# Seed increments and scratch columns in the Vector prologue, and the Scalar warm-up activation, of a hand-synchronised gated SSM plus MoE kernel

A Trainium2 kernel in raw Bass, reviewed for correctness before it was run.

## The reference

~~~python
import numpy as np
import jax
import jax.numpy as jnp
def _softmax(x, axis=-1):
    return jax.nn.softmax(x, axis=axis)
def _gelu(x):
    return jax.nn.gelu(x, approximate=True)
def _silu(x):
    return jax.nn.silu(x)
def _sigmoid(x):
    return jax.nn.sigmoid(x)
def _layernorm(x, axis=-1, eps=1e-05):
    m = jnp.mean(x, axis=axis, keepdims=True)
    v = jnp.var(x, axis=axis, keepdims=True)
    return (x - m) / jnp.sqrt(v + eps)
def _scatter_add(tgt, idx, src, axis=0):
    return tgt.at[idx].add(src)
def _segment_sum(src, seg, n):
    return jax.ops.segment_sum(src, seg, n)
kernel_name = 'mk_flamingo_gated_d1_seqx_r4_d407d1'
def setup_inputs(seed: int=0):
    np.random.seed(seed)
    _w = jnp.asarray
    def _rec_inputs():
        import jax
        import jax.numpy as jnp
        _rk = jax.random.key(seed)
        x = 4.136e-05 + 0.9999 * jax.random.normal(jax.random.fold_in(_rk, 1), (4, 512, 512), jnp.float32)
        _lenS = 512 - jax.random.randint(jax.random.fold_in(_rk, 7), (4,), 0, max(1, 512 // 4) + 1, jnp.int32)
        _lenS2 = 512 - jax.random.randint(jax.random.fold_in(_rk, 8), (4,), 0, max(1, 512 // 4) + 1, jnp.int32)
        _ctx_1024P = jax.random.normal(jax.random.fold_in(_rk, 11), (4, 16, 256), jnp.float32)
        _ctx_1024c = jax.random.dirichlet(jax.random.fold_in(_rk, 511), 0.3 * jnp.ones((16,), jnp.float32), (4, 512))
        _ctx_1024t = jnp.einsum('bsk,bkd->bsd', _ctx_1024c, _ctx_1024P)
        _ctx_1024t = _ctx_1024t * jax.lax.rsqrt(jnp.mean(jnp.square(_ctx_1024t)) + 1e-12) * 0.953939
        ctx_1024 = -0.000292821 + 1.00034 * (_ctx_1024t + 0.3 * jax.random.normal(jax.random.fold_in(_rk, 611), (4, 512, 256), jnp.float32))
        _g = jax.random.normal(jax.random.fold_in(_rk, 9001), (2, 1), jnp.float32)
        _g = jnp.sign(_g) * jnp.maximum(jnp.abs(_g), 1.0) + (_g == 0) * 1.0
        g_xattn = _g[0]
        g_ffn = _g[1]
        return (x, ctx_1024, g_xattn, g_ffn)
    x, ctx_1024, g_xattn, g_ffn = _rec_inputs()
    def _L0_xattn_setup():
        import jax, jax.numpy as jnp
        import numpy as np
        import math
        B, L, DM = (2, 512, 256)
        DS, DC, EXP = (16, 4, 2)
        DI = EXP * DM
        DR = math.ceil(DM / 16)
        DT_MIN, DT_MAX, DT_FLOOR = (0.001, 0.1, 0.0001)
        def _ssm_forward(hidden_states, z, in_proj_w, conv_w, conv_b, x_proj_w, dt_proj_w, dt_proj_b, A_log, D):
            b = hidden_states.shape[0]
            x = jnp.einsum('ed,bld->bel', in_proj_w, hidden_states)
            xp = jnp.pad(x, ((0, 0), (0, 0), (DC - 1, 0)))
            xc = jax.lax.conv_general_dilated(xp, conv_w[:, None, :], window_strides=(1,), padding='VALID', dimension_numbers=('NCH', 'OIH', 'NCH'), feature_group_count=DI)
            u = jax.nn.silu(xc + conv_b[None, :, None])
            x_dbl = jnp.einsum('ke,bel->bkl', x_proj_w, u)
            dt_lo = x_dbl[:, :DR]
            Bm = x_dbl[:, DR:DR + DS]
            Cm = x_dbl[:, DR + DS:]
            delta = jax.nn.softplus(jnp.einsum('er,brl->bel', dt_proj_w, dt_lo) + dt_proj_b[None, :, None])
            A = -jnp.exp(A_log)
            def step(state, xs):
                d_t, B_t, C_t, u_t = xs
                dA = jnp.exp(d_t[..., None] * A)
                state = state * dA + (d_t * u_t)[..., None] * B_t[:, None, :]
                y_t = jnp.einsum('ben,bn->be', state, C_t)
                return (state, y_t)
            xs = (jnp.moveaxis(delta, -1, 0), jnp.moveaxis(Bm, -1, 0), jnp.moveaxis(Cm, -1, 0), jnp.moveaxis(u, -1, 0))
            state0 = jnp.zeros((b, DI, DS), delta.dtype)
            _, ys = jax.lax.scan(step, state0, xs)
            y = jnp.moveaxis(ys, 0, -1)
            y = y + D[None, :, None] * u
            y = y * jax.nn.silu(z)
            return jnp.swapaxes(y, 1, 2)
        key = jax.random.key(seed)
        ks = jax.random.split(key, 8)
        hidden_states = jax.random.normal(ks[0], (B, L, DM), jnp.float32)
        z = jax.random.normal(ks[1], (B, DI, L), jnp.float32)
        in_proj_w = jax.random.normal(ks[2], (DI, DM), jnp.float32) * DM ** (-0.5)
        conv_w = jax.random.normal(ks[3], (DI, DC), jnp.float32) * DC ** (-0.5)
        conv_b = jnp.zeros((DI,), jnp.float32)
        x_proj_w = jax.random.normal(ks[4], (DR + 2 * DS, DI), jnp.float32) * DI ** (-0.5)
        dt_std = DR ** (-0.5)
        dt_proj_w = jax.random.uniform(ks[5], (DI, DR), jnp.float32, -dt_std, dt_std)
        dt = jnp.exp(jax.random.uniform(ks[6], (DI,), jnp.float32) * (math.log(DT_MAX) - math.log(DT_MIN)) + math.log(DT_MIN))
        dt = jnp.clip(dt, DT_FLOOR)
        dt_proj_b = dt + jnp.log(-jnp.expm1(-dt))
        A_log = jnp.log(jnp.broadcast_to(jnp.arange(1, DS + 1, dtype=jnp.float32), (DI, DS)))
        D = jnp.ones((DI,), jnp.float32)
        return dict(hidden_states=hidden_states, z=z, in_proj_w=in_proj_w, conv_w=conv_w, conv_b=conv_b, x_proj_w=x_proj_w, dt_proj_w=dt_proj_w, dt_proj_b=dt_proj_b, A_log=A_log, D=D)
    _L0_xattn_all = _L0_xattn_setup()
    _L0_xattn_in = {k: v for k, v in _L0_xattn_all.items() if k in ('in_proj_w', 'conv_w', 'conv_b', 'x_proj_w', 'dt_proj_w', 'dt_proj_b', 'A_log', 'D')}
    del _L0_xattn_all
    def _L0_ffn_setup():
        import jax, jax.numpy as jnp
        import numpy as np
        E = 8
        TOP_K = 2
        H = 512
        I_MOE = 352
        I_SH = 1408
        B, S = (2, 512)
        def _moe_forward(hidden_states, router_weight, gate_up_proj, down_proj, sh_gate_w, sh_up_w, sh_down_w, shared_gate_w):
            b, s, h = hidden_states.shape
            x = hidden_states.reshape(-1, h)
            shared = jnp.einsum('ti,hi->th', jax.nn.silu(x @ sh_gate_w.T) * (x @ sh_up_w.T), sh_down_w)
            logits = x @ router_weight.T
            probs = jax.nn.softmax(logits.astype(jnp.float32), axis=-1)
            top_v, top_i = jax.lax.top_k(probs, TOP_K)
            top_v = top_v / top_v.sum(axis=-1, keepdims=True)
            combine = (jax.nn.one_hot(top_i, E, dtype=top_v.dtype) * top_v[..., None]).sum(axis=1)
            out = jnp.zeros_like(x)
            for e in range(E):
                gu = x @ gate_up_proj[e].T
                gate, up = (gu[:, :I_MOE], gu[:, I_MOE:])
                cur = jax.nn.silu(gate) * up @ down_proj[e].T
                out = out + cur * combine[:, e:e + 1]
            out = out + jax.nn.sigmoid(x @ shared_gate_w.T) * shared
            return out.reshape(b, s, h)
        key = jax.random.key(seed)
        ks = jax.random.split(key, 8)
        scale = 0.02
        return {'hidden_states': jax.random.normal(ks[0], (B, S, H), dtype=jnp.float32), 'router_weight': jax.random.normal(ks[1], (E, H), dtype=jnp.float32) * scale, 'gate_up_proj': jax.random.normal(ks[2], (E, 2 * I_MOE, H), dtype=jnp.float32) * scale, 'down_proj': jax.random.normal(ks[3], (E, H, I_MOE), dtype=jnp.float32) * scale, 'sh_gate_w': jax.random.normal(ks[4], (I_SH, H), dtype=jnp.float32) * scale, 'sh_up_w': jax.random.normal(ks[5], (I_SH, H), dtype=jnp.float32) * scale, 'sh_down_w': jax.random.normal(ks[6], (H, I_SH), dtype=jnp.float32) * scale, 'shared_gate_w': jax.random.normal(ks[7], (1, H), dtype=jnp.float32) * scale}
    _L0_ffn_all = _L0_ffn_setup()
    _L0_ffn_in = {k: v for k, v in _L0_ffn_all.items() if k in ('router_weight', 'gate_up_proj', 'down_proj', 'sh_gate_w', 'sh_up_w', 'sh_down_w', 'shared_gate_w')}
    del _L0_ffn_all
    return {'x': x, 'ctx_1024': ctx_1024, 'g_xattn': g_xattn, 'g_ffn': g_ffn, 'L0_xattn_in_proj_w': _L0_xattn_in['in_proj_w'], 'L0_xattn_conv_w': _L0_xattn_in['conv_w'], 'L0_xattn_conv_b': _L0_xattn_in['conv_b'], 'L0_xattn_x_proj_w': _L0_xattn_in['x_proj_w'], 'L0_xattn_dt_proj_w': _L0_xattn_in['dt_proj_w'], 'L0_xattn_dt_proj_b': _L0_xattn_in['dt_proj_b'], 'L0_xattn_A_log': _L0_xattn_in['A_log'], 'L0_xattn_D': _L0_xattn_in['D'], 'L0_ffn_router_weight': _L0_ffn_in['router_weight'], 'L0_ffn_gate_up_proj': _L0_ffn_in['gate_up_proj'], 'L0_ffn_down_proj': _L0_ffn_in['down_proj'], 'L0_ffn_sh_gate_w': _L0_ffn_in['sh_gate_w'], 'L0_ffn_sh_up_w': _L0_ffn_in['sh_up_w'], 'L0_ffn_sh_down_w': _L0_ffn_in['sh_down_w'], 'L0_ffn_shared_gate_w': _L0_ffn_in['shared_gate_w']}
def reference(x, ctx_1024, g_xattn, g_ffn, L0_xattn_in_proj_w, L0_xattn_conv_w, L0_xattn_conv_b, L0_xattn_x_proj_w, L0_xattn_dt_proj_w, L0_xattn_dt_proj_b, L0_xattn_A_log, L0_xattn_D, L0_ffn_router_weight, L0_ffn_gate_up_proj, L0_ffn_down_proj, L0_ffn_sh_gate_w, L0_ffn_sh_up_w, L0_ffn_sh_down_w, L0_ffn_shared_gate_w):
    import jax
    import jax.numpy as jnp
    def _L0_xattn_ref(hidden_states, z, in_proj_w, conv_w, conv_b, x_proj_w, dt_proj_w, dt_proj_b, A_log, D):
        import jax, jax.numpy as jnp
        import numpy as np
        import math
        B, L, DM = (2, 512, 256)
        DS, DC, EXP = (16, 4, 2)
        DI = EXP * DM
        DR = math.ceil(DM / 16)
        DT_MIN, DT_MAX, DT_FLOOR = (0.001, 0.1, 0.0001)
        def _ssm_forward(hidden_states, z, in_proj_w, conv_w, conv_b, x_proj_w, dt_proj_w, dt_proj_b, A_log, D):
            b = hidden_states.shape[0]
            x = jnp.einsum('ed,bld->bel', in_proj_w, hidden_states)
            xp = jnp.pad(x, ((0, 0), (0, 0), (DC - 1, 0)))
            xc = jax.lax.conv_general_dilated(xp, conv_w[:, None, :], window_strides=(1,), padding='VALID', dimension_numbers=('NCH', 'OIH', 'NCH'), feature_group_count=DI)
            u = jax.nn.silu(xc + conv_b[None, :, None])
            x_dbl = jnp.einsum('ke,bel->bkl', x_proj_w, u)
            dt_lo = x_dbl[:, :DR]
            Bm = x_dbl[:, DR:DR + DS]
            Cm = x_dbl[:, DR + DS:]
            delta = jax.nn.softplus(jnp.einsum('er,brl->bel', dt_proj_w, dt_lo) + dt_proj_b[None, :, None])
            A = -jnp.exp(A_log)
            def step(state, xs):
                d_t, B_t, C_t, u_t = xs
                dA = jnp.exp(d_t[..., None] * A)
                state = state * dA + (d_t * u_t)[..., None] * B_t[:, None, :]
                y_t = jnp.einsum('ben,bn->be', state, C_t)
                return (state, y_t)
            xs = (jnp.moveaxis(delta, -1, 0), jnp.moveaxis(Bm, -1, 0), jnp.moveaxis(Cm, -1, 0), jnp.moveaxis(u, -1, 0))
            state0 = jnp.zeros((b, DI, DS), delta.dtype)
            _, ys = jax.lax.scan(step, state0, xs)
            y = jnp.moveaxis(ys, 0, -1)
            y = y + D[None, :, None] * u
            y = y * jax.nn.silu(z)
            return jnp.swapaxes(y, 1, 2)
        return _ssm_forward(hidden_states, z, in_proj_w, conv_w, conv_b, x_proj_w, dt_proj_w, dt_proj_b, A_log, D)
    def _L0_ffn_ref(hidden_states, router_weight, gate_up_proj, down_proj, sh_gate_w, sh_up_w, sh_down_w, shared_gate_w):
        import jax, jax.numpy as jnp
        import numpy as np
        E = 8
        TOP_K = 2
        H = 512
        I_MOE = 352
        I_SH = 1408
        B, S = (2, 512)
        def _moe_forward(hidden_states, router_weight, gate_up_proj, down_proj, sh_gate_w, sh_up_w, sh_down_w, shared_gate_w):
            b, s, h = hidden_states.shape
            x = hidden_states.reshape(-1, h)
            shared = jnp.einsum('ti,hi->th', jax.nn.silu(x @ sh_gate_w.T) * (x @ sh_up_w.T), sh_down_w)
            logits = x @ router_weight.T
            probs = jax.nn.softmax(logits.astype(jnp.float32), axis=-1)
            top_v, top_i = jax.lax.top_k(probs, TOP_K)
            top_v = top_v / top_v.sum(axis=-1, keepdims=True)
            combine = (jax.nn.one_hot(top_i, E, dtype=top_v.dtype) * top_v[..., None]).sum(axis=1)
            out = jnp.zeros_like(x)
            for e in range(E):
                gu = x @ gate_up_proj[e].T
                gate, up = (gu[:, :I_MOE], gu[:, I_MOE:])
                cur = jax.nn.silu(gate) * up @ down_proj[e].T
                out = out + cur * combine[:, e:e + 1]
            out = out + jax.nn.sigmoid(x @ shared_gate_w.T) * shared
            return out.reshape(b, s, h)
        return _moe_forward(hidden_states, router_weight, gate_up_proj, down_proj, sh_gate_w, sh_up_w, sh_down_w, shared_gate_w)
    x = x + jnp.tanh(g_xattn[0]) * _L0_xattn_ref(ctx_1024, _layernorm(x, axis=-1), L0_xattn_in_proj_w, L0_xattn_conv_w, L0_xattn_conv_b, L0_xattn_x_proj_w, L0_xattn_dt_proj_w, L0_xattn_dt_proj_b, L0_xattn_A_log, L0_xattn_D)
    x = x + jnp.tanh(g_ffn[0]) * _L0_ffn_ref(_layernorm(x, axis=-1), L0_ffn_router_weight, L0_ffn_gate_up_proj, L0_ffn_down_proj, L0_ffn_sh_gate_w, L0_ffn_sh_up_w, L0_ffn_sh_down_w, L0_ffn_shared_gate_w)
    return x
_drawn_inputs = setup_inputs
def setup_inputs(seed=0):
    import zlib
    import numpy as np
    out = dict(_drawn_inputs(seed))
    spreads = {'L0_xattn_conv_b': (0.0, 0.277), 'L0_xattn_D': (1.0, 0.2)}
    factors = {'L0_xattn_dt_proj_w': 6.598, 'L0_xattn_dt_proj_b': 2.912, 'L0_ffn_shared_gate_w': 7.205}
    for name, (base, spread) in spreads.items():
        noise = np.random.default_rng([zlib.crc32(name.encode()), seed]).standard_normal(out[name].shape)
        drawn = base * np.exp(spread * noise) if base else spread * noise
        out[name] = jnp.asarray(drawn.astype(out[name].dtype))
    for name, factor in factors.items():
        out[name] = (out[name] * factor).astype(out[name].dtype)
    return out
~~~

## The kernel before

This version failed with a data race:

~~~text
RaceCondition: Single-core race (core 0)
WRITE(seedbox) without proper synchronization with prior op WRITE(seedbox) which is DVE instruction #15, but this WRITE is only synchronized with DVE instructions through #0.
Prior Instruction I-1755 : DVE Memset out=[dt.float32@seedbox_set:[[4, 128], [1, 1]]] mode=Const constant=0  update:S[scan_done]++1
Current Instruction I-1757 : DVE Memset out=[dt.float32@seedbox_set:[[4, 128], [1, 1]]] mode=Const constant=0  update:S[yadd_done]++1
~~~

~~~python
from contextlib import ExitStack
import numpy as np
import concourse.bass as bass
from concourse import mybir
ALU = mybir.AluOpType
ACT = mybir.ActivationFunctionType
F32 = mybir.dt.float32
F16 = mybir.dt.float16
U32 = mybir.dt.uint32
P = 128
B, L, DI = 4, 512, 512
DM = 256
DS, DC = 16, 4
DR = 16
E, I_MOE, I_SH = 8, 352, 1408
ET = DI // P
KT = DM // P
XD = DR + 2 * DS
NP = DS // 2
SL = NP * ET
CH = (E * I_MOE + I_SH) // P
SH_ROWS = I_SH // I_MOE
TROWS = E + SH_ROWS
R = E + 1
HALF = 3 * 512
EPS = 1e-5
WS = 64.0
HS = 8.0
SEED = 2
LOOPS = CH // ET
def chunk_segments(c):
    out, p = [], 0
    while p < P:
        row = (c * P + p) // I_MOE
        q = min(P, (row + 1) * I_MOE - c * P)
        out.append((p, q, row))
        p = q
    return out
def program(nc, x_nat, x_t, ctx_t, g_xattn, g_ffn, win_t, conv_w, conv_b, xproj_t, dt_t, dt_b, a_log, d_skip,
            router_t, w_raw, ident_in, out):
    w_split = nc.dram_tensor("w_split", [CH, P, 2 * HALF], F16, kind="Internal").ap()
    bc_dram = nc.dram_tensor("bc_dram", [2 * DS, L], F32, kind="Internal").ap()
    table_dram = nc.dram_tensor("table_dram", [TROWS, L], F32, kind="Internal").ap()
    with ExitStack() as ctx:
        def sb(name, shape, dt=F32):
            return ctx.enter_context(nc.sbuf_tensor(name, shape, dt))
        def psum(name, shape):
            return ctx.enter_context(nc.psum_tensor(name, shape, F32))
        def sem(name):
            return ctx.enter_context(nc.semaphore(name))
        win = sb("win", [P, KT, DI])
        cw = sb("cw", [P, ET, DC])
        cbias = sb("cbias", [P, ET])
        xproj = sb("xproj", [P, ET, XD])
        dtw = sb("dtw", [DR, DI])
        dtb = sb("dtb", [P, ET])
        amat = sb("amat", [P, ET, DS])
        dhalf = sb("dhalf", [P, ET])
        rout = sb("rout", [P, ET, R])
        ident = sb("ident", [P, P])
        mean_w = sb("mean_w", [P, P])
        zeros16 = sb("zeros16", [P, P], F16)
        gates = sb("gates", [P, 2])
        eps = sb("eps", [P, 1])
        one = sb("one", [P, 1])
        iota = sb("iota", [P, E])
        seedbox = sb("seedbox", [P, 4])
        ctxb = sb("ctxb", [P, KT, L])
        xn = sb("xn", [P, ET, L])
        xt = sb("xt", [P, ET, L])
        x1 = sb("x1", [P, ET, L])
        xh = sb("xh", [P, ET, L], F16)
        xl = sb("xl", [P, ET, L], F16)
        tmp_a = sb("tmp_a", [P, ET, L])
        tmp_b = sb("tmp_b", [P, ET, 516])
        tmp_c = sb("tmp_c", [P, ET, L])
        tb = tmp_b[:, :, 0:L]
        du = sb("du", [P, ET, L])
        delta = sb("delta", [P, ET, L])
        y2 = sb("y2", [P, ET, 2, L])
        xdbl = sb("xdbl", [XD, L])
        stats = sb("stats", [P, ET, 6])
        mv = sb("mv", [P, ET, 2])
        lnv = sb("lnv", [P, ET])
        rstd = sb("rstd", [P, ET])
        lg = sb("lg", [P, ET, 16])
        top = sb("top", [P, ET, 8])
        topi = sb("topi", [P, ET, 8], U32)
        topf = sb("topf", [P, ET, 2])
        gap = sb("gap", [P, ET])
        e2 = sb("e2", [P, ET])
        den = sb("den", [P, ET])
        p1 = sb("p1", [P, ET])
        p2 = sb("p2", [P, ET])
        sg = sb("sg", [P, ET])
        hot = sb("hot", [P, ET, E])
        hot2 = sb("hot2", [P, ET, E])
        comb = sb("comb", [P, ET, TROWS])
        combt = sb("combt", [TROWS, L])
        bc = sb("bc", [P, 2, 4, L])
        da = sb("da", [P, 2, 2, L])
        dbu = sb("dbu", [P, 2, 2, L])
        st = sb("st", [P, 2, 2, L])
        prod = sb("prod", [P, 2, 2, L])
        wring = sb("wring", [P, 4, 2 * HALF], F16)
        scale = sb("scale", [P, 4, L])
        mbuf = sb("mbuf", [P, 6, L])
        w32 = mbuf[:, :, :].rearrange("p (s a) l -> p s (a l)", s=2)
        th, act_a, act_b = mbuf[:, 0, :], mbuf[:, 1, :], mbuf[:, 2, :]
        hf = mbuf[:, 3:6, :]
        hhi = sb("hhi", [P, 3, L], F16)
        hlo = sb("hlo", [P, 3, L], F16)
        acc = psum("acc", [P, ET, L])
        ps_g = psum("ps_g", [P, L])
        ps_u = psum("ps_u", [P, L])
        ps = [psum("ps_0", [P, L]), psum("ps_1", [P, L])]
        names = """consts seeds const_dve const_act const_dve2
            ctx_in xn_in xt_in bn_stats bn_aggr ln1 rstd_ok z_ok tz_ok gate_ok inproj xp_ok pads conv tanh_u u_ok
            xproj_ok xdbl_ok bc_stored dt_ok dtv_ok abs_ok e1_ok ln_ok relu_ok back_ok corr_ok sum1_ok delta_ok y_init
            front_ok bc_in da_ready dbu_ready scan_done prod_ready yadd_done
            ysum yg x1_ok mean_ok xc_ok sq_ok var_ok ln2 rs_ok xnorm xh_ok xl_ok logits lg_ok top_ok topi_ok topf_ok
            gap_ok e2_ok den_ok p1_ok p2_ok hot_ok comb_ok tsg sg_ok combt_ps combt_ok table_ok
            g_ready u_ready g_used u_used tanh_done hmul_done hi_done hlo_done down_done open_ok fin_ok out_done
            prep_hi prep_lo""".split()
        s = {n: sem(n) for n in names}
        raw_in = [sem(f"raw_in{i}") for i in range(2)]
        stored = [sem(f"stored{i}") for i in range(4)]
        w_in = [sem(f"w_in{i}") for i in range(4)]
        scale_in = [sem(f"scale_in{i}") for i in range(4)]
        fills = [len(range(i, CH, 4)) for i in range(4)]
        N_CONST = 14
        block = ctx.enter_context(nc.Block())
        @block.sync
        def _(sp):
            def load_row(bb, first):
                if not first:
                    sp.wait_ge(s["inproj"], ET * bb)
                    sp.wait_ge(s["ysum"], bb)
                    sp.wait_ge(s["yg"], bb)
                sp.dma_start(ctxb[:], ctx_t[bass.ds(bb, 1)].rearrange("b p k l -> p (b k) l")).then_inc(s["ctx_in"], 16)
                sp.dma_start(xn[:], x_nat[bass.ds(bb, 1)].rearrange("b p k l -> p (b k) l")).then_inc(s["xn_in"], 16)
            def load_xt(bb, first):
                if not first:
                    sp.wait_ge(s["x1_ok"], bb)
                sp.dma_start(xt[:], x_t[bass.ds(bb, 1)].rearrange("b p k l -> p (b k) l")).then_inc(s["xt_in"], 16)
            def store_bc(bb):
                sp.wait_ge(s["xdbl_ok"], bb + 1)
                sp.dma_start(bc_dram, xdbl[DR:XD, :]).then_inc(s["bc_stored"], 16)
                sp.wait_ge(s["bc_stored"], 16 * (bb + 1))
            def load_bc(bb, j, peeled_first=False):
                if not peeled_first:
                    sp.wait_ge(s["bc_in"], 16 * (NP * bb + j))
                src = bass.AP(bc_dram.tensor, 2 * L * j, [[0, P], [DS * L, 2], [1, 2 * L]])
                sp.dma_start(bc[:, bass.ds(j % 2, 1), :, :].rearrange("p o (a n) l -> p (o a) (n l)", a=2), src)\
                    .then_inc(s["bc_in"], 16)
            def bc_slot_free(bb, j):
                sp.wait_ge(s["prod_ready"], SL * bb + ET * (j - 1))
                sp.wait_ge(s["dbu_ready"], SL * bb + ET * (j - 1))
            def load_raw(c, slot):
                sp.dma_start(w32[:, slot, :], w_raw[bass.ds(c, 1)].rearrange("c p n -> p (c n)")).then_inc(raw_in[slot], 16)
            def store_split(c, slot):
                sp.dma_start(w_split[bass.ds(c, 1)].rearrange("c p n -> p (c n)"), wring[:, slot, :])\
                    .then_inc(stored[slot], 16)
            def load_w(c, slot):
                sp.dma_start(wring[:, slot, :], w_split[bass.ds(c, 1)].rearrange("c p n -> p (c n)"))\
                    .then_inc(w_in[slot], 16)
            def load_scale(b, c, i, k, j):
                pass
            for n, (dst, src) in enumerate([
                (win[:], win_t), (cw[:], conv_w), (cbias[:], conv_b), (xproj[:], xproj_t), (dtw[:], dt_t),
                (dtb[:], dt_b), (amat[:], a_log), (dhalf[:], d_skip), (rout[:], router_t), (ident[:], ident_in),
                (gates[:, 0:1], bass.AP(g_xattn.tensor, 0, [[0, P], [1, 1]])),
                (gates[:, 1:2], bass.AP(g_ffn.tensor, 0, [[0, P], [1, 1]])),
            ]):
                sp.dma_start(dst, src).then_inc(s["consts"], 16)
            load_row(0, True)
            load_xt(0, True)
            load_raw(0, 0)
            load_raw(1, 1)
            store_bc(0)
            load_bc(0, 0, True)
            load_bc(0, 1)
            def prep_trip(j, last):
                for i in range(4):
                    c = 4 * j + i
                    sp.wait_ge(s["prep_lo"], c + 1)
                    store_split(c, i)
                    if not (last and i == 3):
                        load_raw(c + 2, i % 2)
                if not last:
                    bc_slot_free(0, j + 2)
                    load_bc(0, j + 2)
            with sp.Fori(0, LOOPS - 2) as j:
                prep_trip(j, False)
            for i in range(4):
                c = 4 * (LOOPS - 2) + i
                sp.wait_ge(s["prep_lo"], c + 1)
                store_split(c, i)
                load_raw(c + 2, i % 2)
            prep_trip(LOOPS - 1, True)
            sp.wait_ge(s["prep_lo"], CH)
            store_split(CH - 1, 0)
            for i in range(4):
                sp.wait_ge(stored[i], 16 * fills[i])
            def scale_dmas(b, c):
                for p, q, row in chunk_segments(c):
                    src = bass.AP(table_dram.tensor, L * row, [[0, q - p], [1, L]])
                    sp.dma_start(scale[p:q, c % 4, :], src).then_inc(scale_in[c % 4], 16)
            def mixture_dmas(b, scan_next):
                for i in (1, 2, 3, 0):
                    sp.wait_ge(s["down_done"], SEED + CH * b)
                    load_w(i, i)
                if scan_next:
                    load_row(b + 1, False)
                    load_xt(b + 1, False)
                sp.wait_ge(s["combt_ok"], b + 1)
                sp.dma_start(table_dram, combt[:, :]).then_inc(s["table_ok"], 16)
                sp.wait_ge(s["table_ok"], 16 * (b + 1))
                for c in range(CH):
                    if scan_next and c == 3:
                        sp.wait_ge(s["prod_ready"], SL * (b + 1))
                    if c >= 4:
                        sp.wait_ge(s["hmul_done"], CH * b + c - 3)
                    scale_dmas(b, c)
                    if scan_next and c == 3:
                        store_bc(b + 1)
                        load_bc(b + 1, 0, True)
                        load_bc(b + 1, 1)
                    if scan_next and c >= 4 and c % 4 == 3 and c // 4 + 1 < NP:
                        bc_slot_free(b + 1, c // 4 + 1)
                        load_bc(b + 1, c // 4 + 1)
                    if c + 4 < CH:
                        sp.wait_ge(s["down_done"], SEED + CH * b + c + 1)
                        load_w(c + 4, c % 4)
            def store_out(b):
                sp.wait_ge(s["fin_ok"], b + 2)
                sp.dma_start(out[bass.ds(b, 1)].rearrange("b p k l -> p (b k) l"), tmp_a[:]).then_inc(s["out_done"], 16)
            with sp.Fori(0, B - 1) as b:
                mixture_dmas(b, True)
                store_out(b)
            mixture_dmas(B - 1, False)
            store_out(B - 1)
            sp.wait_ge(s["out_done"], 16 * B)
        @block.tensor
        def _(pe):
            def front(bb, first):
                if not first:
                    pe.wait_ge(s["combt_ok"], bb)
                pe.wait_ge(s["ctx_in"], 16 * (bb + 1))
                for e in range(ET):
                    if e >= 2:
                        pe.wait_ge(s["xp_ok"], ET * bb + e - 1)
                    for k in range(KT):
                        last = pe.matmul(ps[e % 2][:], win[:, k, e * P:(e + 1) * P], ctxb[:, k, :],
                                         start=(k == 0), stop=(k == KT - 1))
                    last.then_inc(s["inproj"], 1)
                pe.wait_ge(s["xp_ok"], ET * bb + ET)
                for e in range(ET):
                    pe.wait_ge(s["u_ok"], ET * bb + e + 1)
                    last = pe.matmul(ps[0][0:XD, :], xproj[:, e, :], du[:, e, :], start=(e == 0), stop=(e == ET - 1))
                last.then_inc(s["xproj_ok"], 1)
                pe.wait_ge(s["xdbl_ok"], bb + 1)
                for e in range(ET):
                    if e >= 2:
                        pe.wait_ge(s["dtv_ok"], ET * bb + e - 1)
                    pe.matmul(ps[e % 2][:], dtw[:, e * P:(e + 1) * P], xdbl[0:DR, :], start=True, stop=True)\
                        .then_inc(s["dt_ok"], 1)
            def link(bb):
                pe.wait_ge(s["dtv_ok"], ET * (bb + 1))
                pe.wait_ge(s["x1_ok"], bb + 1)
                for e in range(ET):
                    last = pe.matmul(ps[0][:], mean_w[:], x1[:, e, :], start=(e == 0), stop=(e == ET - 1))
                last.then_inc(s["mean_ok"], 1)
                pe.wait_ge(s["sq_ok"], bb + 1)
                for e in range(ET):
                    last = pe.matmul(ps[1][:], mean_w[:], tmp_c[:, e, :], start=(e == 0), stop=(e == ET - 1))
                last.then_inc(s["var_ok"], 1)
                pe.wait_ge(s["xnorm"], bb + 1)
                for t in range(ET):
                    for e in range(ET):
                        last = pe.matmul(ps[0][:, t * 16:t * 16 + R], tb[:, e, t * P:(t + 1) * P], rout[:, e, :],
                                         start=(e == 0), stop=(e == ET - 1))
                last.then_inc(s["logits"], 1)
                pe.wait_ge(s["comb_ok"], bb + 1)
                for t in range(ET):
                    last = pe.transpose(ps[1][0:TROWS, t * P:(t + 1) * P], comb[:, t, :], ident[:])
                last.then_inc(s["combt_ps"], 1)
            def wslice(slot, low, part, k):
                at = HALF * low + 512 * part + P * k
                return wring[:, slot, at:at + P]
            def up(b, c_wait, slot, g):
                pe.wait_ge(w_in[slot], c_wait)
                for part, bank, used, ready in ((0, ps_g, "g_used", "g_ready"), (1, ps_u, "u_used", "u_ready")):
                    pe.wait_ge(s[used], g + 1)
                    n = 0
                    for k in range(ET):
                        for low, rhs in ((0, xh), (0, xl), (1, xh)):
                            last = pe.matmul(bank[:], wslice(slot, low, part, k), rhs[:, k, :],
                                             start=(n == 0), stop=(n == 3 * ET - 1))
                            n += 1
                    last.then_inc(s[ready], 1)
            def down(slot, hslot, g, closing=False):
                pe.wait_ge(s["hlo_done"], g + SEED + 1)
                for m in range(ET):
                    for n, (low, rhs) in enumerate(((0, hhi), (0, hlo), (1, hhi))):
                        last = pe.matmul(acc[:, m, :], wslice(slot, low, 2, m), rhs[:, hslot, :],
                                         start=False, stop=(closing and n == 2), skip_group_check=True)
                last.then_inc(s["down_done"], 1)
            def mixture(b):
                pe.wait_ge(s["xl_ok"], b + 1)
                pe.wait_ge(s["fin_ok"], b + 1)
                for m in range(ET):
                    pe.matmul(acc[:, m, :], zeros16[:], xh[:, m, :], start=True, stop=False, skip_group_check=True)
                up(b, 16 * (fills[0] * b + 1), 0, CH * b)
                with pe.Fori(0, LOOPS) as j:
                    for i in range(4):
                        c = 4 * j + i
                        nxt = (i + 1) % 4
                        up(b, 16 * (fills[nxt] * b + j + (2 if i == 3 else 1)), nxt, CH * b + c + 1)
                        down(i, i % 2, CH * b + c)
                down(0, 2, CH * b + CH - 1, closing=True)
            pe.wait_ge(s["consts"], 16 * 12)
            pe.wait_ge(s["const_dve"], 4)
            front(0, True)
            link(0)
            with pe.Fori(0, B - 1) as b:
                front(b + 1, False)
                mixture(b)
                link(b + 1)
            mixture(B - 1)
        @block.scalar
        def _(act):
            def front(bb, first):
                act.wait_ge(s["bn_aggr"], ET * (bb + 1))
                act.activation(lnv[:], mv[:, :, 1], ACT.Ln, bias=eps[:, 0:1]).then_inc(s["ln1"], 1)
                act.wait_ge(s["ln1"], bb + 1)
                act.activation(rstd[:], lnv[:], ACT.Exp, scale=-0.5).then_inc(s["rstd_ok"], 1)
                act.wait_ge(s["pads"], bb + 1)
                for e in range(ET):
                    act.wait_ge(s["inproj"], ET * bb + e + 1)
                    act.activation(tmp_b[:, e, DC - 1:DC - 1 + L], ps[e % 2][:], ACT.Copy).then_inc(s["xp_ok"], 1)
                act.wait_ge(s["z_ok"], ET * (bb + 1))
                act.activation(tmp_a[:], xn[:], ACT.Tanh, scale=0.5).then_inc(s["tz_ok"], 1)
                for e in range(ET):
                    act.wait_ge(s["conv"], DC * (ET * bb + e + 1))
                    act.activation(tmp_c[:, e, :], delta[:, e, :], ACT.Tanh, scale=0.5).then_inc(s["tanh_u"], 1)
                act.wait_ge(s["xproj_ok"], bb + 1)
                act.activation(xdbl[:], ps[0][0:XD, :], ACT.Copy, scale=0.5).then_inc(s["xdbl_ok"], 1)
                for e in range(ET):
                    act.wait_ge(s["dt_ok"], ET * bb + e + 1)
                    act.activation(tb[:, e, :], ps[e % 2][:], ACT.Identity, bias=dtb[:, e:e + 1])\
                        .then_inc(s["dtv_ok"], 1)
                act.wait_ge(s["dtv_ok"], ET * (bb + 1))
                act.wait_ge(s["gate_ok"], bb + 1)
                act.activation(tmp_a[:], tb, ACT.Abs).then_inc(s["abs_ok"], 1)
                act.wait_ge(s["abs_ok"], bb + 1)
                act.activation(tmp_a[:], tmp_a[:], ACT.Exp, scale=-1.0).then_inc(s["e1_ok"], 1)
                act.wait_ge(s["e1_ok"], bb + 1)
                act.activation(tmp_c[:], tmp_a[:], ACT.Ln, bias=one[:, 0:1]).then_inc(s["ln_ok"], 1)
            def decay(gs, j, e):
                act.wait_ge(s["scan_done"], gs + 1)
                act.activation(da[:, e % 2, 0, :], delta[:, e, :], ACT.Exp, scale=amat[:, e, bass.ds(2 * j, 1)])
                act.activation(da[:, e % 2, 1, 1:L], delta[:, e, 1:L], ACT.Exp, scale=amat[:, e, bass.ds(2 * j + 1, 1)])\
                    .then_inc(s["da_ready"], 1)
            def link(bb):
                act.wait_ge(s["xc_ok"], bb + 1)
                act.activation(tmp_c[:], tb, ACT.Square).then_inc(s["sq_ok"], 1)
                act.wait_ge(s["var_ok"], bb + 1)
                act.activation(tmp_a[:, 0, :], ps[1][:], ACT.Ln, bias=eps[:, 0:1]).then_inc(s["ln2"], 1)
                act.wait_ge(s["ln2"], bb + 1)
                act.activation(tmp_a[:, 1, :], tmp_a[:, 0, :], ACT.Exp, scale=-0.5).then_inc(s["rs_ok"], 1)
                act.wait_ge(s["xnorm"], bb + 1)
                act.activation(xh[:], tb, ACT.Copy).then_inc(s["xh_ok"], 1)
                act.wait_ge(s["gap_ok"], bb + 1)
                act.activation(e2[:], gap[:], ACT.Exp).then_inc(s["e2_ok"], 1)
                act.wait_ge(s["lg_ok"], bb + 1)
                act.activation(sg[:], lg[:, :, E], ACT.Tanh, scale=0.5).then_inc(s["tsg"], 1)
                act.wait_ge(s["combt_ps"], bb + 1)
                act.activation(combt[:], ps[1][0:TROWS, :], ACT.Copy).then_inc(s["combt_ok"], 1)
            def squash(g):
                act.wait_ge(s["g_ready"], g + 1)
                act.activation(th, ps_g[:], ACT.Tanh, scale=0.5 / WS).then_inc(s["tanh_done"], 1)
            def high(g, hslot):
                act.wait_ge(s["hmul_done"], g + 1)
                act.wait_ge(s["down_done"], g + 1)
                act.activation(hhi[:, hslot, :], hf[:, hslot, :], ACT.Copy).then_inc(s["hi_done"], 1)
            def split(c, i):
                act.activation(wring[:, i, 0:HALF], w32[:, i % 2, :], ACT.Copy, scale=WS).then_inc(s["prep_hi"], 1)
            act.wait_ge(s["consts"], 16 * 12)
            act.activation(amat[:], amat[:], ACT.Exp).then_inc(s["const_act"], 1)
            act.activation(gates[:], gates[:], ACT.Tanh).then_inc(s["const_act"], 1)
            act.wait_ge(s["const_dve"], 4)
            act.wait_ge(s["const_dve2"], 3)
            front(0, True)
            act.wait_ge(s["front_ok"], 1)
            act.activation(e2[:], gates[:, 0:1].broadcast_to([P, ET]) if False else rstd[:], ACT.Exp)
            for i in range(4):
                act.wait_ge(raw_in[i % 2], 16 * (i // 2 + 1))
                decay(i, 0, i)
                split(i, i)
            with act.Fori(1, NP) as j:
                for i in range(4):
                    decay(4 * j + i, j, i)
                    act.wait_ge(raw_in[i % 2], 16 * (2 * j + i // 2 + 1))
                    act.wait_ge(stored[i], 16 * j)
                    split(4 * j + i, i)
            act.wait_ge(raw_in[0], 16 * (CH + 1) // 2)
            act.wait_ge(stored[0], 16 * (fills[0] - 1))
            split(CH - 1, 0)
            link(0)
            def mixture(b, scan_next):
                with act.Fori(0, LOOPS) as j:
                    for i in range(4):
                        g = CH * b + 4 * j + i
                        squash(g)
                        if scan_next:
                            decay(SL * (b + 1) + 4 * j + i, j, i)
                        high(g, i % 2)
                squash(CH * b + CH - 1)
                high(CH * b + CH - 1, 2)
            with act.Fori(0, B - 1) as b:
                front(b + 1, False)
                act.wait_ge(s["front_ok"], b + 2)
                act.activation(e2[:], rstd[:], ACT.Exp)
                mixture(b, True)
                link(b + 1)
            mixture(B - 1, False)
        @block.vector
        def _(ve):
            def front(bb, first):
                ve.wait_ge(s["xn_in"], 16 * (bb + 1))
                for e in range(ET):
                    ve.bn_stats(stats[:, e, :], xn[:, e, :]).then_inc(s["bn_stats"], 1)
                ve.wait_ge(s["bn_stats"], ET * (bb + 1))
                ve.memset(tmp_b[:, :, 0:DC - 1], 0.0).then_inc(s["pads"], 1)
                for e in range(ET):
                    ve.bn_aggr(mv[:, e, :], stats[:, e, :]).then_inc(s["bn_aggr"], 1)
                ve.wait_ge(s["rstd_ok"], bb + 1)
                for e in range(ET):
                    ve.tensor_scalar(xn[:, e, :], xn[:, e, :], mv[:, e, 0:1], rstd[:, e:e + 1], ALU.subtract, ALU.mult)\
                        .then_inc(s["z_ok"], 1)
                n = DC * ET * bb
                for e in range(ET):
                    ve.wait_ge(s["xp_ok"], ET * bb + e + 1)
                    ve.tensor_scalar(delta[:, e, :], tmp_b[:, e, 0:L], cw[:, e, 0:1], cbias[:, e:e + 1], ALU.mult, ALU.add)\
                        .then_inc(s["conv"], 1)
                    for k in range(1, DC):
                        ve.wait_ge(s["conv"], n + DC * e + k)
                        ve.scalar_tensor_tensor(out=delta[:, e, :], in0=tmp_b[:, e, k:k + L], scalar=cw[:, e, k:k + 1],
                                                in1=delta[:, e, :], op0=ALU.mult, op1=ALU.add).then_inc(s["conv"], 1)
                ve.wait_ge(s["tz_ok"], bb + 1)
                ve.scalar_tensor_tensor(out=xn[:], in0=tmp_a[:], scalar=1.0, in1=xn[:], op0=ALU.add, op1=ALU.mult)\
                    .then_inc(s["gate_ok"], 1)
                for e in range(ET):
                    ve.wait_ge(s["tanh_u"], ET * bb + e + 1)
                    ve.scalar_tensor_tensor(out=du[:, e, :], in0=tmp_c[:, e, :], scalar=1.0, in1=delta[:, e, :],
                                            op0=ALU.add, op1=ALU.mult).then_inc(s["u_ok"], 1)
                ve.wait_ge(s["u_ok"], ET * (bb + 1))
                for e in range(ET):
                    ve.tensor_scalar(y2[:, e, 0, :], du[:, e, :], dhalf[:, e:e + 1], None, ALU.mult)
                ve.memset(y2[:, :, 1, :], 0.0).then_inc(s["y_init"], 1)
                ve.wait_ge(s["dtv_ok"], ET * (bb + 1))
                ve.wait_ge(s["e1_ok"], bb + 1)
                ve.tensor_scalar(delta[:], tb, 0.0, None, ALU.max).then_inc(s["relu_ok"], 1)
                ve.wait_ge(s["relu_ok"], bb + 1)
                ve.tensor_scalar(tb, tmp_a[:], 1.0, 1.0, ALU.add, ALU.subtract).then_inc(s["back_ok"], 1)
                ve.wait_ge(s["back_ok"], bb + 1)
                ve.tensor_tensor(tb, tmp_a[:], tb, ALU.subtract).then_inc(s["corr_ok"], 1)
                ve.wait_ge(s["corr_ok"], bb + 1)
                ve.wait_ge(s["ln_ok"], bb + 1)
                ve.tensor_tensor(tmp_c[:], tmp_c[:], tb, ALU.add).then_inc(s["sum1_ok"], 1)
                ve.wait_ge(s["sum1_ok"], bb + 1)
                ve.tensor_tensor(delta[:], delta[:], tmp_c[:], ALU.add).then_inc(s["delta_ok"], 1)
                ve.wait_ge(s["delta_ok"], bb + 1)
                ve.wait_ge(s["y_init"], bb + 1)
                ve.wait_ge(s["xproj_ok"], bb + 1)
                ve.scalar_tensor_tensor(out=du[:], in0=delta[:], scalar=0.5, in1=du[:], op0=ALU.mult, op1=ALU.mult)\
                    .then_inc(s["front_ok"], 1)
            def scan(gs, e):
                ve.wait_ge(s["da_ready"], gs + 1)
                ve.wait_ge(s["dbu_ready"], gs + 1)
                ve.tensor_tensor_scan(st[:, e % 2, :, :].rearrange("p n l -> p (n l)"),
                                      da[:, e % 2, :, :].rearrange("p n l -> p (n l)"),
                                      dbu[:, e % 2, :, :].rearrange("p n l -> p (n l)"),
                                      0.0, ALU.mult, ALU.add).then_inc(s["scan_done"], 1)
            def readout(gs, j, e):
                ve.wait_ge(s["scan_done"], gs + SEED + 1)
                ve.wait_ge(s["yadd_done"], gs + 1)
                ve.tensor_tensor(prod[:, e % 2, :, :], st[:, e % 2, :, :],
                                 bc[:, bass.ds(j % 2, 1), 2:4, :].rearrange("p o n l -> p (o n) l"), ALU.mult)\
                    .then_inc(s["prod_ready"], 1)
            def split_low(c, i):
                ve.wait_ge(s["prep_hi"], c + 1)
                ve.scalar_tensor_tensor(out=wring[:, i, HALF:2 * HALF], in0=w32[:, i % 2, :], scalar=WS,
                                        in1=wring[:, i, 0:HALF], op0=ALU.mult, op1=ALU.subtract)\
                    .then_inc(s["prep_lo"], 1)
            def link(bb):
                ve.wait_ge(s["yadd_done"], SL * (bb + 1) + SEED)
                ve.tensor_tensor(tmp_a[:], y2[:, :, 0, :], y2[:, :, 1, :], ALU.add).then_inc(s["ysum"], 1)
                ve.wait_ge(s["ysum"], bb + 1)
                ve.tensor_tensor(tmp_a[:], tmp_a[:], xn[:], ALU.mult).then_inc(s["yg"], 1)
                ve.wait_ge(s["yg"], bb + 1)
                ve.wait_ge(s["xt_in"], 16 * (bb + 1))
                ve.scalar_tensor_tensor(out=x1[:], in0=tmp_a[:], scalar=gates[:, 0:1], in1=xt[:], op0=ALU.mult,
                                        op1=ALU.add).then_inc(s["x1_ok"], 1)
                ve.wait_ge(s["mean_ok"], bb + 1)
                for e in range(ET):
                    last = ve.tensor_tensor(tb[:, e, :], x1[:, e, :], ps[0][:], ALU.subtract)
                last.then_inc(s["xc_ok"], 1)
                ve.wait_ge(s["rs_ok"], bb + 1)
                for e in range(ET):
                    last = ve.tensor_tensor(tb[:, e, :], tb[:, e, :], tmp_a[:, 1, :], ALU.mult)
                last.then_inc(s["xnorm"], 1)
                ve.wait_ge(s["xh_ok"], bb + 1)
                ve.wait_ge(s["xnorm"], bb + 1)
                ve.tensor_tensor(xl[:], tb, xh[:], ALU.subtract).then_inc(s["xl_ok"], 1)
                ve.wait_ge(s["logits"], bb + 1)
                ve.tensor_copy(lg[:, :, 0:R], ps[0][:, 0:64].rearrange("p (t c) -> p t c", t=ET)[:, :, 0:R])\
                    .then_inc(s["lg_ok"], 1)
                ve.wait_ge(s["lg_ok"], bb + 1)
                ve.memset(gap[:], 0.0)
                for t in range(ET):
                    last = ve.max(top[:, t, :], lg[:, t, 0:E])
                last.then_inc(s["top_ok"], 1)
                ve.wait_ge(s["top_ok"], bb + 1)
                ve.tensor_tensor(gap[:], top[:, :, 1], top[:, :, 0], ALU.subtract).then_inc(s["gap_ok"], 1)
                for t in range(ET):
                    last = ve.max_index(topi[:, t, :], top[:, t, :], lg[:, t, 0:E])
                last.then_inc(s["topi_ok"], 1)
                ve.wait_ge(s["topi_ok"], bb + 1)
                ve.tensor_copy(topf[:], topi[:, :, 0:2]).then_inc(s["topf_ok"], 1)
                ve.wait_ge(s["e2_ok"], bb + 1)
                ve.tensor_scalar(den[:], e2[:], 1.0, None, ALU.add).then_inc(s["den_ok"], 1)
                ve.wait_ge(s["den_ok"], bb + 1)
                ve.reciprocal(p1[:], den[:]).then_inc(s["p1_ok"], 1)
                ve.wait_ge(s["p1_ok"], bb + 1)
                ve.wait_ge(s["topf_ok"], bb + 1)
                ve.tensor_tensor(p2[:], p1[:], e2[:], ALU.mult).then_inc(s["p2_ok"], 1)
                ve.wait_ge(s["p2_ok"], bb + 1)
                for t in range(ET):
                    ve.tensor_scalar(hot[:, t, :], iota[:], topf[:, t, 0:1], p1[:, t:t + 1], ALU.is_equal, ALU.mult)
                    last = ve.tensor_scalar(hot2[:, t, :], iota[:], topf[:, t, 1:2], p2[:, t:t + 1], ALU.is_equal, ALU.mult)
                last.then_inc(s["hot_ok"], 1)
                ve.wait_ge(s["hot_ok"], bb + 1)
                ve.tensor_tensor(hot[:], hot[:], hot2[:], ALU.add).then_inc(s["sg_ok"], 1)
                ve.wait_ge(s["sg_ok"], bb + 1)
                ve.tensor_scalar(comb[:, :, 0:E], hot[:], HS / (2 * WS * WS), None, ALU.mult)
                ve.wait_ge(s["tsg"], bb + 1)
                for r in range(E, TROWS):
                    last = ve.tensor_scalar(comb[:, :, r], sg[:], 1.0, 0.5 * HS / (2 * WS * WS), ALU.add, ALU.mult)
                last.then_inc(s["comb_ok"], 1)
            def silu_gate(g):
                ve.wait_ge(s["tanh_done"], g + 1)
                ve.scalar_tensor_tensor(out=act_a, in0=th, scalar=1.0, in1=ps_g[:], op0=ALU.add, op1=ALU.mult)\
                    .then_inc(s["g_used"], 1)
            def hidden(g, i, hslot, scale_count):
                ve.wait_ge(s["g_used"], g + 2)
                ve.wait_ge(s["u_ready"], g + 1)
                ve.tensor_tensor(act_b, act_a, ps_u[:], ALU.mult).then_inc(s["u_used"], 1)
                ve.wait_ge(s["u_used"], g + 2)
                ve.wait_ge(scale_in[i], scale_count)
                ve.wait_ge(s["hlo_done"], g + 1)
                ve.tensor_tensor(hf[:, hslot, :], act_b, scale[:, i, :], ALU.mult).then_inc(s["hmul_done"], 1)
            def low(g, hslot):
                ve.wait_ge(s["hi_done"], g + 1)
                ve.tensor_tensor(hlo[:, hslot, :], hf[:, hslot, :], hhi[:, hslot, :], ALU.subtract)\
                    .then_inc(s["hlo_done"], 1)
            ve.memset(mean_w[:], 1.0 / DI).then_inc(s["const_dve"], 1)
            ve.memset(zeros16[:], 0.0).then_inc(s["const_dve"], 1)
            ve.memset(eps[:], EPS).then_inc(s["const_dve"], 1)
            ve.memset(one[:], 1.0).then_inc(s["const_dve"], 1)
            for e in range(E):
                ve.memset(iota[:, e:e + 1], float(e))
            for n in range(2):
                ve.memset(da[:, n, 1, 0:1], 0.0)
            for name, count in (("scan_done", SEED), ("yadd_done", SEED), ("hlo_done", SEED), ("down_done", SEED),
                                ("g_used", 1), ("u_used", 1), ("fin_ok", 1)):
                for n in range(count):
                    ve.memset(seedbox[:, n:n + 1], 0.0).then_inc(s[name], 1)
            ve.wait_ge(s["consts"], 16 * 12)
            ve.wait_ge(s["const_act"], 2)
            ve.tensor_scalar(amat[:], amat[:], -1.0, None, ALU.mult).then_inc(s["const_dve2"], 1)
            ve.tensor_scalar(dhalf[:], dhalf[:], 0.5, None, ALU.mult).then_inc(s["const_dve2"], 1)
            ve.tensor_scalar(gates[:, 0:1], gates[:, 0:1], 0.5, None, ALU.mult)
            ve.tensor_scalar(gates[:, 1:2], gates[:, 1:2], 1.0 / (WS * HS), None, ALU.mult).then_inc(s["const_dve2"], 1)
            ve.wait_ge(s["const_dve2"], 3)
            front(0, True)
            with ve.Fori(0, NP) as j:
                ve.wait_ge(s["bc_in"], 16 * (j + 1))
                for i in range(4):
                    scan(4 * j + i, i)
                    split_low(4 * j + i, i)
                    readout(4 * j + i, j, i)
            split_low(CH - 1, 0)
            link(0)
            def scale_fills(i, upto):
                return sum(len(chunk_segments(c)) for c in range(i, upto, 4))
            def mixture(b, scan_next):
                for c in range(CH):
                    g = CH * b + c
                    i = c % 4
                    silu_gate(g)
                    on = scan_next and c < SL
                    if on:
                        if i == 0:
                            ve.wait_ge(s["bc_in"], 16 * (NP * (b + 1) + c // 4 + 1))
                        scan(SL * (b + 1) + c, i)
                    hidden(g, i, i % 2 if c < CH - 1 else 2, 16 * (scale_fills(i, CH) * b + scale_fills(i, c + 1)))
                    if on:
                        readout(SL * (b + 1) + c, c // 4, i)
                    low(g, i % 2 if c < CH - 1 else 2)
                ve.wait_ge(s["down_done"], CH * (b + 1) + SEED)
                for m in range(ET):
                    last = ve.scalar_tensor_tensor(out=tmp_a[:, m, :], in0=acc[:, m, :], scalar=gates[:, 1:2],
                                                   in1=x1[:, m, :], op0=ALU.mult, op1=ALU.add)
                last.then_inc(s["fin_ok"], 1)
                ve.wait_ge(s["out_done"], 16 * (b + 1))
            with ve.Fori(0, B - 1) as b:
                front(b + 1, False)
                mixture(b, True)
                link(b + 1)
            mixture(B - 1, False)
        @block.gpsimd
        def _(pool):
            def inject(gs, slot, e):
                pool.wait_ge(s["scan_done"], gs + 1)
                pool.tensor_tensor(dbu[:, e % 2, :, :], du[:, e:e + 1, :].broadcast_to([P, 2, L]),
                                   bc[:, slot, 0:2, :], ALU.mult).then_inc(s["dbu_ready"], 1)
            def add(gs, e):
                pool.wait_ge(s["prod_ready"], gs + 1)
                pool.tensor_tensor(y2[:, e, :, :], y2[:, e, :, :], prod[:, e % 2, :, :], ALU.add)\
                    .then_inc(s["yadd_done"], 1)
            def scan(bb):
                with pool.Fori(0, NP // 2) as jj:
                    pool.wait_ge(s["front_ok"], bb + 1)
                    for slot in range(2):
                        pool.wait_ge(s["bc_in"], 16 * (NP * bb + 2 * jj + slot + 1))
                        gs = SL * bb + 8 * jj + 4 * slot
                        inject(gs, slot, 0)
                        for i in range(1, 4):
                            inject(gs + i, slot, i)
                            add(gs + i - 1, i - 1)
                        add(gs + 3, 3)
            scan(0)
            with pool.Fori(1, B) as bb:
                scan(bb)
def kernel(x, ctx_1024, g_xattn, g_ffn, L0_xattn_in_proj_w, L0_xattn_conv_w, L0_xattn_conv_b, L0_xattn_x_proj_w,
           L0_xattn_dt_proj_w, L0_xattn_dt_proj_b, L0_xattn_A_log, L0_xattn_D, L0_ffn_router_weight,
           L0_ffn_gate_up_proj, L0_ffn_down_proj, L0_ffn_sh_gate_w, L0_ffn_sh_up_w, L0_ffn_sh_down_w,
           L0_ffn_shared_gate_w):
    import concourse.bacc as bacc
    from concourse.bass_utils import run_bass_kernel_spmd
    def tiles(a):
        return np.asarray(a).reshape(-1, P, a.shape[-1]).transpose(1, 0, 2)
    x = np.asarray(x)
    gu = np.asarray(L0_ffn_gate_up_proj)
    gate = np.concatenate([gu[:, :I_MOE].reshape(-1, DI), L0_ffn_sh_gate_w])
    up = np.concatenate([gu[:, I_MOE:].reshape(-1, DI), L0_ffn_sh_up_w])
    down = np.concatenate([np.asarray(L0_ffn_down_proj).transpose(0, 2, 1).reshape(-1, DI),
                           np.asarray(L0_ffn_sh_down_w).T])
    def by_chunk(w):
        return w.reshape(CH, P, ET, P).transpose(0, 3, 2, 1).reshape(CH, P, ET * P)
    arrays = {
        "x_nat": x.reshape(B, ET, P, L).transpose(0, 2, 1, 3),
        "x_t": x.transpose(0, 2, 1).reshape(B, ET, P, L).transpose(0, 2, 1, 3),
        "ctx_t": np.asarray(ctx_1024).transpose(0, 2, 1).reshape(B, KT, P, L).transpose(0, 2, 1, 3),
        "g_xattn": g_xattn,
        "g_ffn": g_ffn,
        "win_t": tiles(np.asarray(L0_xattn_in_proj_w).T),
        "conv_w": tiles(L0_xattn_conv_w),
        "conv_b": np.asarray(L0_xattn_conv_b).reshape(ET, P).T,
        "xproj_t": tiles(np.asarray(L0_xattn_x_proj_w).T),
        "dt_t": np.asarray(L0_xattn_dt_proj_w).T,
        "dt_b": np.asarray(L0_xattn_dt_proj_b).reshape(ET, P).T,
        "a_log": tiles(L0_xattn_A_log),
        "d_skip": np.asarray(L0_xattn_D).reshape(ET, P).T,
        "router_t": tiles(np.concatenate([L0_ffn_router_weight, L0_ffn_shared_gate_w]).T),
        "w_raw": np.concatenate([by_chunk(gate), by_chunk(up), down.reshape(CH, P, DI)], axis=2),
        "ident_in": np.eye(P, dtype=np.float32),
    }
    arrays = {k: np.ascontiguousarray(v) for k, v in arrays.items()}
    nc = bacc.Bacc("TRN2", target_bir_lowering=False, num_devices=1)
    aps = [nc.dram_tensor(k, v.shape, mybir.dt.from_np(v.dtype), kind="ExternalInput").ap() for k, v in arrays.items()]
    out = nc.dram_tensor("out_t", (B, P, ET, L), F32, kind="ExternalOutput").ap()
    program(nc, *aps, out)
    r = run_bass_kernel_spmd(nc, [arrays], core_ids=[0])
    got = r.results[0]["out_t"]
    return got.transpose(0, 3, 2, 1).reshape(B, L, DI)
~~~

## The change

The kernel runs four batch rows through a gated state-space layer and a routed MoE layer on five hand-synchronised engines. The scan of row b+1 is interleaved with the expert matmuls of row b. Several semaphores get starting credit from small memsets, and this version gives each memset its own `seedbox` column so that no two write the same bytes. The `Exp` after each front half, whose value is not used, now writes `lnv` instead of `e2`, so it no longer touches a tensor that the router math reads.

~~~diff
--- before.py
+++ after.py
@@ -63,9 +63,9 @@
         gates = sb("gates", [P, 2])
         eps = sb("eps", [P, 1])
         one = sb("one", [P, 1])
         iota = sb("iota", [P, E])
-        seedbox = sb("seedbox", [P, 4])
+        seedbox = sb("seedbox", [P, 16])
         ctxb = sb("ctxb", [P, KT, L])
         xn = sb("xn", [P, ET, L])
         xt = sb("xt", [P, ET, L])
         x1 = sb("x1", [P, ET, L])
@@ -392,9 +392,9 @@
             act.wait_ge(s["const_dve"], 4)
             act.wait_ge(s["const_dve2"], 3)
             front(0, True)
             act.wait_ge(s["front_ok"], 1)
-            act.activation(e2[:], gates[:, 0:1].broadcast_to([P, ET]) if False else rstd[:], ACT.Exp)
+            act.activation(lnv[:], rstd[:], ACT.Exp)
             for i in range(4):
                 act.wait_ge(raw_in[i % 2], 16 * (i // 2 + 1))
                 decay(i, 0, i)
                 split(i, i)
@@ -420,9 +420,9 @@
                 high(CH * b + CH - 1, 2)
             with act.Fori(0, B - 1) as b:
                 front(b + 1, False)
                 act.wait_ge(s["front_ok"], b + 2)
-                act.activation(e2[:], rstd[:], ACT.Exp)
+                act.activation(lnv[:], rstd[:], ACT.Exp)
                 mixture(b, True)
                 link(b + 1)
             mixture(B - 1, False)
         @block.vector
@@ -572,12 +572,14 @@
             for e in range(E):
                 ve.memset(iota[:, e:e + 1], float(e))
             for n in range(2):
                 ve.memset(da[:, n, 1, 0:1], 0.0)
+            at = 0
             for name, count in (("scan_done", SEED), ("yadd_done", SEED), ("hlo_done", SEED), ("down_done", SEED),
                                 ("g_used", 1), ("u_used", 1), ("fin_ok", 1)):
                 for n in range(count):
-                    ve.memset(seedbox[:, n:n + 1], 0.0).then_inc(s[name], 1)
+                    ve.memset(seedbox[:, at:at + 1], 0.0).then_inc(s[name], 1)
+                    at += 1
             ve.wait_ge(s["consts"], 16 * 12)
             ve.wait_ge(s["const_act"], 2)
             ve.tensor_scalar(amat[:], amat[:], -1.0, None, ALU.mult).then_inc(s["const_dve2"], 1)
             ve.tensor_scalar(dhalf[:], dhalf[:], 0.5, None, ALU.mult).then_inc(s["const_dve2"], 1)
~~~

## The check

The check is the build for the chip, then a run in the instruction-level simulator with its race detector on. The run must end, and the outputs must be finite and agree with the reference within bounds. The ways it can end:

A. it passes
B. a data race: two accesses to the same memory (SBUF, PSUM or DRAM) that nothing orders, a PSUM bank conflict among them
C. a semaphore race: a wait that different increments can meet, or an increment or clear that is not ordered with a wait and can change what the wait sees
D. deadlock or hang: instructions wait on each other for ever, whether the build finds the cycle, the simulator stops, or the run times out
E. NaN or inf turns up in an output or on the way
F. wrong values: finite, but they differ from the reference by more than the check allows
G. a read of memory that was never written or still holds another tile's data, or an access out of bounds
H. the build refuses the kernel: no space, an operand or instruction that the hardware rules do not allow, or a check of the builder such as low-precision accumulation
I. the chip stops the program with an error

## The review, before the run

**The edit itself.** The seeds number 2+2+2+2+1+1+1 = 11, and `seedbox` has 16 columns, so the reported overlap is gone. The new `lnv` write follows `ln1` and `z_ok`, which order it after the earlier write and read of `lnv`. The next `Ln` into `lnv` waits on `bn_aggr`, long after later Scalar increments have been consumed. SBUF comes to about 208,800 bytes per partition against about 208 KiB usable (the Trainium skill's SBUF page). PSUM uses exactly eight banks.

**Row 0 front.** Each same-engine read-after-write has a wait, for example `conv >= n + DC*e + k`, `relu_ok`, `back_ok` and `sum1_ok`. `ps[e % 2]` reuse is held by `xp_ok` and `dtv_ok`. The zeroed `da[:, n, 1, 0:1]` is covered by `const_dve2`. Safe.

**Row 0 scan and weight preparation.** `da` and `dbu` reuse is held by `scan_done >= gs+1`, and `prod` by `yadd_done >= gs+1`. `st` reuse is ordered through the Pool's `add` and then `dbu_ready`. The `raw_in` counts (17 loads in slot 0) and `stored` counts (`fills[0]` = 9) match. Two `bc` slots are loaded before trip 0, so nothing starves. Safe.

**link(0).** `tmp_a`, `tmp_b` and `tmp_c` are handed over through `x1_ok`, `xc_ok`, `sq_ok`, `rs_ok` and `xnorm`. Router columns 9 to 15 of `lg` are never read. The `mbuf`/`w32` alias is ordered through `prep_lo`, `w_in` and `g_ready`. Safe.

**Semaphores with two incrementers.** `down_done` (Vector seeds, then Tensor) and `yadd_done` (seeds, then Pool) are ordered, because the second engine first waits on later Vector work.

**Mixture(0) with the scan of row 1.** This is the least trusted place. CH = 33, SL = 32, NP = 8, SEED = 2, b = 0.

- SP, at the end of c = 0, runs `sp.wait_ge(s["down_done"], SEED + CH * b + c + 1)`, which needs 3. The seeds give only 2, so `down` of chunk 0 must finish.
- Tensor's `down` of chunk 0 waits `hlo_done >= g + SEED + 1` = 3. That needs Vector's `low(0)`.
- Before reaching `down(0)`, Tensor runs `up` for chunk 1, which needs `u_used >= 2`. That count comes from Vector's `hidden(0)`.
- Vector at c = 0 runs `silu_gate(0)`. Then, before `scan`, `hidden` and `low`, it waits `bc_in >= 16 * (NP * (b + 1) + c // 4 + 1)` = 144.
- Row 0 made eight `bc` loads, so `bc_in` stands at 128. The ninth is `load_bc(b + 1, 0, True)`.
- SP issues that load only under `if scan_next and c == 3`, after the `down_done` waits of c = 0, 1 and 2.

The cycle is closed: SP waits for down(0), down(0) waits for Vector, Vector waits for bc(1,0), and bc(1,0) sits behind SP's wait. No other instruction increments `bc_in`, and nothing but the two seeds and Tensor's `down` increments `down_done`.

The other engines cannot help. Scalar gets through `squash(0)` and one `decay`, then stops in `high(0)` on `hmul_done >= 1`. Pool stops on the same `bc_in >= 144`. Row 0's own scan avoided this because `store_bc(0)` and two `load_bc` calls come before its loop.

It would break the cycle to put `store_bc(b+1)` and the first two loads before the first `down_done` wait inside the chunk loop. They can go there, since `xdbl_ok` for row b+1 comes from the front half.

**Could something fail earlier?** front(1) reuses `delta`, `du`, `y2`, `xdbl` and `tmp_b`. Their readers are covered by `da_ready`, `dbu_ready`, `yadd_done`, `bc_stored` (through `bc_in`) and `logits`. A missed race there is the main alternative. The final numerics are not reached.

Chances: A 2%, B 5%, C 1%, D 88%, E 1%, F 1%, G 1%, H 1%, I 0%.

Forecast: D.

## The result

The version deadlocked.

~~~text
DeadlockException: Deadlock detected!
simulate(): machine quiescent with 29 timeline(s) still parked — deadlock:
  core 0 I-1596: parked on SemWait { wait: SyncWait { sync_type: semaphore, id: 176, ant_name: Some("hmul_done"), wait_mode: sem_ge_reg, wait_value: None, wait_reg: Some("Activation_tmp_1570") }, receive_overhead_ns: 4 }
  core 0 I-236: parked on SemWait { wait: SyncWait { sync_type: semaphore, id: 179, ant_name: Some("down_done"), wait_mode: sem_ge_reg, wait_value: None, wait_reg: Some("SP_tmp_233") }, receive_overhead_ns: 0 }
  core 0 I-3621: parked on SemWait { wait: SyncWait { sync_type: semaphore, id: 136, ant_name: Some("bc_in"), wait_mode: sem_ge_reg, wait_value: None, wait_reg: Some("DVE_tmp_2123") }, receive_overhead_ns: 11 }
  core 0 I-3655: parked on SemWait { wait: SyncWait { sync_type: semaphore, id: 136, ant_name: Some("bc_in"), wait_mode: sem_ge_reg, wait_value: None, wait_reg: Some("Pool_tmp_3469") }, receive_overhead_ns: 8 }
  core 0 I-841: parked on DeviceAcquire { device: Engine { engine: PE, component: WAIT_STAGE }, role: OTHER, parts: DeviceParts { mask: 65535, mode: 0 } }
  core 0 I-841: parked on SemWait { wait: SyncWait { sync_type: semaphore, id: 174, ant_name: Some("u_used"), wait_mode: sem_ge_reg, wait_value: None, wait_reg: Some("PE_tmp_825") }, receive_overhead_ns: 29 }
  core 0 I-842: parked on DeviceAcquire { device: Engine { engine: PE, component: WAIT_STAGE }, role: OTHER, parts: DeviceParts { mask: 65535, mode: 0 } }
  core 0 I-843: parked on DeviceAcquire { device: Engine { engine: PE, component: WAIT_STAGE }, role: OTHER, parts: DeviceParts { mask: 65535, mode: 0 } }
  core 0 I-844: parked on DeviceAcquire { device: Engine { engine: PE, component: WAIT_STAGE }, role: OTHER, parts: DeviceParts { mask: 65535, mode: 0 } }
  core 0 I-845: parked on DeviceAcquire { device: Engine { engine: PE, component: WAIT_STAGE }, role: OTHER, parts: DeviceParts { mask: 65535, mode: 0 } }
  core 0 I-846: parked on DeviceAcquire { device: Engine { engine: PE, component: WAIT_STAGE }, role: OTHER, parts: DeviceParts { mask: 65535, mode: 0 } }
  core 0 I-847: parked on DeviceAcquire { device: Engine { engine: PE, component: WAIT_STAGE }, role: OTHER, parts: DeviceParts { mask: 65535, mode: 0 } }
  core 0 I-848: parked on DeviceAcquire { device: Engine { engine: PE, component: WAIT_STAGE }, role: OTHER, parts: DeviceParts { mask: 65535, mode: 0 } }
  core 0 I-852: parked on DeviceAcquire { device: Engine { engine: PE, component: WAIT_STAGE }, role: OTHER, parts: Dev
~~~

## The repair

A later version passed the same check. Against the failing version:

~~~diff
--- before.py
+++ after.py
@@ -217,12 +217,12 @@
                 sp.dma_start(table_dram, combt[:, :]).then_inc(s["table_ok"], 16)
                 sp.wait_ge(s["table_ok"], 16 * (b + 1))
                 for c in range(CH):
-                    if scan_next and c == 3:
+                    if scan_next and c == 0:
                         sp.wait_ge(s["prod_ready"], SL * (b + 1))
                     if c >= 4:
                         sp.wait_ge(s["hmul_done"], CH * b + c - 3)
                     scale_dmas(b, c)
-                    if scan_next and c == 3:
+                    if scan_next and c == 0:
                         store_bc(b + 1)
                         load_bc(b + 1, 0, True)
                         load_bc(b + 1, 1)
~~~

## Which parts matter

Each of these was run through the same check:

- only the part of the repair at lines 220 to 220 (from `if scan_next and c == 3:`) of the failing version: deadlocked, as before
- only the part of the repair at lines 225 to 225 (from `if scan_next and c == 3:`) of the failing version: passed the check

## Why

The fault is the place of row b+1's first B/C loads in SP's chunk loop:

`if scan_next and c == 3:` guarding `store_bc(b + 1)`, `load_bc(b + 1, 0, True)` and `load_bc(b + 1, 1)`.

These sit behind the wait that ends each earlier trip: `sp.wait_ge(s["down_done"], SEED + CH * b + c + 1)`.

Take b = 0, with SEED = 2, CH = 33, NP = 8. In code order:

- **SP.** The waits for `SEED + CH * b` before the loop need 2, which the seeds supply. At the end of trip c = 0 SP needs `down_done` >= 3, so Tensor's `down` of chunk 0 must finish. The loads come later, in trip c = 3.
- **Tensor.** In `mixture`, `up` for chunk 1 comes before `down` for chunk 0. It needs `u_used` >= 2. The seed gives 1, and the next increment is in Vector's `hidden` for chunk 0.
- **Vector.** At c = 0, `silu_gate` runs. Then `ve.wait_ge(s["bc_in"], 16 * (NP * (b + 1) + c // 4 + 1))` needs 144, ahead of `scan` and `hidden`.
- **`bc_in`.** Row 0 issues two loads before its preparation loop and six inside it (j = 0 to 5 load j + 2). That is 8 loads, or 128. The ninth is `load_bc(1, 0, True)`, behind SP's wait.

So SP waits for Tensor, Tensor for Vector, and Vector for a DMA that SP has not reached. Scalar and Pool only follow. After `squash(0)` and one `decay`, Scalar needs `hmul_done` >= 1 in `high(0)`. Pool needs the same `bc_in` of 144.

The message shows this set: SP parked on `down_done`, DVE and Pool on `bc_in`, Activation on `hmul_done`, and I-841 on `u_used` among the PE entries. It prints registers, not values, and the listing is cut off. The numbers are counted from the code.

The reviewed edit gave the seeds separate columns and moved the warm-up output to `lnv`. Neither touches this cycle. The SP lines are the same in the version before, which stopped earlier, on the seed race.

**The repair.** Line 225, which moves the store and the two loads to c = 0, is the cure. Run alone it passes. The loads now precede the first `down_done` wait that needs one of row b's own chunks. They need `xdbl_ok` >= b + 2, which comes from `front(b + 1)`. Tensor, Scalar and Vector all run that before `mixture(b)`.

Line 220 alone deadlocks as before, because it moves only `sp.wait_ge(s["prod_ready"], SL * (b + 1))` and leaves the loads at c = 3. It is not needed for the pass. The code shows why: before the chunk loop SP waits `combt_ok` >= b + 1, which comes at the end of `link(b)`. That link first waited `yadd_done >= SL * (bb + 1) + SEED`, every Pool add waited on its `prod_ready`, and every readout waited on its scan, which waited on the Pool's `dbu_ready`. Row b's reads of `bc` are therefore finished before the new loads start. Keeping the wait beside the loads makes the guard explicit, but adds no ordering.

This is a cure, not a silenced check: no wait was weakened, and the missing producer was moved ahead of the wait that blocked it.

## On a chip

A chip would hang too: the engines stop on the same semaphores, and no instruction that can still be reached raises them. This rests on the kernel's own waits and on the Trainium skill's page on debugging hangs, which names an unsatisfiable set of semaphore waits as a cause of kernel hangs; it was not run on a chip.

## The review in hindsight

The forecast and the cause were right. The deciding step was to compare Vector's need for `bc_in` >= 144 in the first mixture trip with the 128 that row 0's eight loads give. The review then looked for the ninth load and found it in SP's c = 3 trip, behind the c = 0 wait for `down_done` >= 3. It also put `up` for chunk 1 before `down` for chunk 0, so it had Tensor needing `u_used` >= 2. That is the PE semaphore wait in the message.

Its proposed cure, `store_bc(b+1)` and the first two loads before the first `down_done` wait in the chunk loop, is what line 225 does.

It left one thing unsaid: whether the `prod_ready` wait at c = 3 had to move with the loads. The chain from `combt_ok` back through `yadd_done` shows that it did not, and the run of line 225 alone agrees.

## What to carry to other kernels

When one engine issues the loads of two interleaved streams, list its waits in program order and check that the first load of the next stream stands before any wait whose fulfilment needs that load. Count the semaphore at the first trip of the steady loop: here 8 loads gave 128 against a wait for 144. Before moving a load earlier, check that the earlier readers of its buffer are still ordered before it. When an early race is repaired, trace the rest of the program afresh, because a run that stopped in the prologue said nothing about the loops behind it.
